# A change to a kernel

A Trainium2 kernel in Tile for eight cores. Each change is traced through the code before it is run; then its result is given, and at the end why.

## The inputs

From the reference program:

~~~python
kernel_name = 'mk_prb_d1_jaxref_r8_49486a'
~~~

The reference program's inputs, by name, type and shape, before any split over the cores:

~~~text
L0_attn_hidden_states: bfloat16 [2, 1024, 512]
L0_attn_up_w: bfloat16 [128, 512]
L0_attn_gate_w: bfloat16 [128, 512]
L0_attn_local_point: bfloat16 [128]
L0_attn_local_approx_output: bfloat16 [512, 128]
L0_attn_fuse_weight: bfloat16 [512, 128, 6]
L0_attn_discount_factor: bfloat16 [6]
L0_attn_ffn_gate_w: bfloat16 [1248, 512]
L0_attn_ffn_up_w: bfloat16 [1248, 512]
L0_attn_ffn_down_w: bfloat16 [512, 1248]
L0_ffn_w_gate: bfloat16 [1376, 512]
L0_ffn_w_up: bfloat16 [1376, 512]
L0_ffn_w_down: bfloat16 [512, 1376]
L0_ffn_s_gate: bfloat16 [1]
L0_ffn_s_up: bfloat16 [1]
L0_ffn_s_down: bfloat16 [1]
~~~

## The kernel

This version passes the check below.

~~~python
import math
from contextlib import ExitStack
import concourse.bass as bass
import concourse.masks as masks
from concourse import mybir
from concourse.libnrt import PhysicalAddress, get_dma_mask_from_physical, logical_to_physical_core_id
AX = ("core_a", "core_b", "hbm")
BF = mybir.dt.bfloat16
F32 = mybir.dt.float32
I16 = mybir.dt.int16
A = mybir.AluOpType
ACTF = mybir.ActivationFunctionType
XAX = mybir.AxisListType.X
ET = mybir.EngineType
H = 512
KT = 4
F1 = 1248
F2 = 1376
CH = 344
S7 = math.sqrt(7.0)
EPS = 1e-5
GROUP = [list(range(8))]
def input_shard_spec():
    return {"L0_attn_hidden_states": (None, AX, None)}
def kernel(tc, ins, outs):
    nc = tc.nc
    out = outs[0]
    x_d = ins["L0_attn_hidden_states"]
    V, S, G, P = nc.vector, nc.scalar, nc.gpsimd, nc.tensor
    def after(later, earlier):
        tc.add_manual_dep(
            later.ins, earlier.ins.name,
            mybir.DependencyInfo(mybir.DependencyClass.Sync, mybir.DependencyReason.DATA),
            reason="order",
        )
    with ExitStack() as es:
        wp = es.enter_context(tc.sbuf_pool(name="wp", bufs=1))
        sp = es.enter_context(tc.sbuf_pool(name="sp", bufs=1))
        rot = es.enter_context(tc.sbuf_pool(name="rot", bufs=3))
        tip = es.enter_context(tc.sbuf_pool(name="tip", bufs=4))
        work = es.enter_context(tc.psum_pool(name="work", bufs=4))
        accp = es.enter_context(tc.psum_pool(name="accp", bufs=2))
        d2p = es.enter_context(tc.psum_pool(name="d2p", bufs=2))
        es.enter_context(tc.manual_schedule(engines={ET.PE, ET.Activation, ET.DVE, ET.SP, ET.Pool}))
        def wt(shape, dt, name):
            return wp.tile(shape, dt, name=name)
        def st(shape, name, dt=F32):
            return sp.tile(shape, dt, name=name)
        SH = F2 * H // 8
        SHF = SH // 128
        xb = wt([128, 2, H], BF, "xb")
        shard = wt([128, 3, SHF], BF, "shard")
        gnat = wt([128, H], BF, "gnat")
        unat = wt([128, H], BF, "unat")
        lnat = wt([128, 4, 128], BF, "lnat")
        fnat = wt([128, 4, 768], BF, "fnat")
        for t in range(2):
            nc.sync.dma_start(out=xb[:, t, :], in_=x_d[t, :, :])
        nc.sync.dma_start(out=gnat[:], in_=ins["L0_attn_gate_w"][:, :])
        def load_shard(eng, pid, i, k):
            eng.dma_start(
                out=shard[:, i, :],
                in_=ins[k][:, :].flatten()[bass.ds(pid * SH, SH)].rearrange("(p f) -> p f", p=128),
            )
        pid_a = S.partition_id()
        pid_s = nc.sync.partition_id()
        load_shard(nc.scalar, pid_a, 0, "L0_ffn_w_gate")
        load_shard(nc.scalar, pid_a, 1, "L0_ffn_w_up")
        load_shard(nc.sync, pid_s, 2, "L0_ffn_w_down")
        nc.sync.dma_start(out=unat[:], in_=ins["L0_attn_up_w"][:, :])
        nc.sync.dma_start(
            out=lnat[:], in_=ins["L0_attn_local_approx_output"].rearrange("(p a) s -> p a s", a=4)
        )
        f_src = ins["L0_attn_fuse_weight"].rearrange("(h p a) s g -> h p a (s g)", h=2, a=2)
        nc.sync.dma_start(out=fnat[:, 0:2, :], in_=f_src[0])
        wz = wt([128, 512], BF, "wz")
        V.memset(wz[:].bitcast(F32), 0.0)
        ones = st([128, 128], "ones")
        V.memset(ones[:], 1.0)
        tb = st([128, 2], "tb")
        S.activation(tb[:, 0:1], ones[:, 0:1], ACTF.Silu)
        ident = st([128, 128], "ident", BF)
        masks.make_identity(nc, ident[:])
        mhalf = st([128, 2], "mhalf")
        G.memset(mhalf[:], -0.5)
        ecst = st([128, 6], "ecst")
        G.memset(ecst[:], math.e)
        lp = st([128, 1], "lp", BF)
        disc = st([128, 6], "disc", BF)
        G.dma_start(out=disc[:], in_=ins["L0_attn_discount_factor"][:].partition_broadcast(128))
        G.dma_start(out=lp[:], in_=ins["L0_attn_local_point"].rearrange("(p o) -> p o", o=1))
        sc3 = st([128, 3], "sc3", BF)
        for i, k in enumerate(("L0_ffn_s_gate", "L0_ffn_s_up", "L0_ffn_s_down")):
            G.dma_start(out=sc3[:, i : i + 1], in_=ins[k][:].partition_broadcast(128))
        warm = work.tile([128, 512], F32, name="warm", tag="w")
        for i in range(10):
            P.matmul(warm[:], lhsT=wz[:, 0:128], rhs=wz[:], start=True, stop=True)
        allp = st([128, 8, 5], "allp")
        with tc.collective(replica_groups=GROUP, shared_outs=[allp[:]], sems=1) as cc:
            stt = st([128, 2, 6], "stt")
            mv = st([128, 2, 2], "mv")
            ve = st([128, 2], "ve")
            rstd = st([128, 2], "rstd")
            rm = st([128, 6], "rm")
            cm = st([128, 6], "cm")
            lpf = st([128, 1], "lpf")
            junk = wt([128, H], BF, "junk")
            junk2 = wt([128, SHF], BF, "junk2")
            part = st([128, 5], "part")
            sa = st([128, 2], "sa")
            xn = wt([128, 2, H], BF, "xn")
            def abs_dev(t):
                S.activation(
                    junk[:], xb[:, t, :], ACTF.Abs, scale=-1.0, bias=mv[:, t, 0:1], accum_out=sa[:, t : t + 1]
                )
            for t in range(2):
                V.bn_stats(out=stt[:, t, :], in_=xb[:, t, :])
                V.bn_aggr(out=mv[:, t, :], in_=stt[:, t, :])
            V.tensor_scalar(rm[:, 0:1], disc[:, 0:1], -1.0, None, A.mult)
            V.tensor_scalar(ve[:], mv[:, :, 1], EPS, None, A.add)
            V.tensor_tensor(rm[:, 1:6], disc[:, 0:5], disc[:, 1:6], A.subtract)
            V.tensor_copy(lpf[:], lp[:])
            G.tensor_tensor(rstd[:], ve[:], mhalf[:], A.pow)
            C0, C1 = 500, 240
            abs_dev(0)
            S.activation(junk2[:, 0:C0], shard[:, 0, 0:C0], ACTF.Abs, accum_out=part[:, 0:1])
            S.activation(junk2[:, 0:C1], shard[:, 1, 0:C1], ACTF.Abs, accum_out=part[:, 1:2])
            S.activation(junk2[:], shard[:, 2, :], ACTF.Abs, accum_out=part[:, 2:3])
            V.tensor_reduce(part[:, 3:4], shard[:, 0, C0:SHF], XAX, A.add, apply_absolute_value=True)
            V.tensor_reduce(part[:, 4:5], shard[:, 1, C1:SHF], XAX, A.add, apply_absolute_value=True)
            for t in range(2):
                done = V.tensor_scalar(
                    xn[:, t, :], xb[:, t, :], mv[:, t, 0:1], rstd[:, t : t + 1], A.subtract, A.mult
                )
            after(nc.sync.dma_start(out=fnat[:, 2:4, :], in_=f_src[1]), done)
            cc.remote_dma_broadcast_einops(allp[:], part[:], remote_sem=cc.sems[0], repeat="R p f -> S p R f")
            cc.wait_inc(cc.sems[0], 16, acquire=[allp[:]])
        G.tensor_tensor(cm[:], ecst[:], rm[:], A.pow)
        def ptile():
            return work.tile([128, KT, 128], BF, name="pt", tag="w")
        xnT = wt([128, KT, 256], BF, "xnT")
        gtT = wt([128, KT, 128], BF, "gtT")
        upT = wt([128, KT, 128], BF, "upT")
        fT = wt([128, 6, H], BF, "fT")
        laoT = wt([128, H], BF, "laoT")
        fv = fnat[:].rearrange("p a (s g) -> p a g s", g=6)
        def lao_tr():
            pt = ptile()
            for a in range(4):
                P.transpose(pt[:, a, :], lnat[:, a, :], ident[:])
            S.copy(laoT[:].rearrange("s (p a) -> s a p", a=4), pt[:])
        def fuse_tr(h, g):
            pt = ptile()
            for i in range(4):
                P.transpose(pt[:, i, :], fv[:, 2 * h + i % 2, g + i // 2, :], ident[:])
            S.copy(
                fT[:, g : g + 2, 256 * h : 256 * h + 256].rearrange("s g (p a) -> s g a p", a=2),
                pt[:].rearrange("s (g a) p -> s g a p", a=2),
            )
        def gu_tr(src, dst, eng):
            pt = ptile()
            for k in range(KT):
                P.transpose(pt[:, k, :], src[:, 128 * k : 128 * k + 128], ident[:])
            eng(dst[:], pt[:])
        gu_tr(gnat, gtT, S.copy)
        abs_dev(1)
        for t in range(2):
            pt = ptile()
            for k in range(KT):
                P.transpose(pt[:, k, :], xn[:, t, 128 * k : 128 * k + 128], ident[:])
            V.tensor_copy(xnT[:, :, 128 * t : 128 * t + 128], pt[:])
        gu_tr(unat, upT, V.tensor_copy)
        ga = work.tile([128, 256], F32, name="ga", tag="w")
        ua = work.tile([128, 256], F32, name="ua", tag="w")
        for k in range(KT):
            P.matmul(ga[:], lhsT=gtT[:, k, :], rhs=xnT[:, k, :], start=k == 0, stop=k == KT - 1)
        for k in range(KT):
            P.matmul(ua[:], lhsT=upT[:, k, :], rhs=xnT[:, k, :], start=k == 0, stop=k == KT - 1)
        beta = st([128, 2], "beta")
        qsx = st([128, 2], "qsx")
        tot = st([128, 5], "tot")
        dl = wt([128, 256], F32, "dl")
        V.scalar_tensor_tensor(beta[:], sa[:], 1.0 / H, rstd[:], A.mult, A.mult)
        V.tensor_scalar(dl[:], ga[:], lpf[:], None, A.subtract)
        V.tensor_scalar(qsx[:], beta[:], EPS, None, A.add)
        V.reciprocal(qsx[:], qsx[:])
        f1g = wt([128, KT, F1], BF, "f1g")
        f1u = wt([128, KT, F1], BF, "f1u")
        f1d = wt([128, 10, H], BF, "f1d")
        f2g = wt([128, KT, F2], BF, "f2g")
        f2u = wt([128, KT, F2], BF, "f2u")
        f2d = wt([128, 11, H], BF, "f2d")
        qb = wt([128, 2, 1408], BF, "qb")
        qT = wt([128, 2, 11, 128], BF, "qT")
        T = nc.sync.dma_start_transpose
        for a, b in ((0, 688), (688, 1376)):
            for w, k in ((f2g, "L0_ffn_w_gate"), (f2u, "L0_ffn_w_up")):
                T(out=w[:, :, a:b], in_=ins[k][a:b, :])
        for a, b in ((0, 640), (640, 1248)):
            for w, k in ((f1g, "L0_attn_ffn_gate_w"), (f1u, "L0_attn_ffn_up_w")):
                T(out=w[:, :, a:b], in_=ins[k][a:b, :])
        T(out=f2d[:, 0:5, :], in_=ins["L0_ffn_w_down"][:, 0:640])
        T(out=f2d[:, 5:11, :], in_=ins["L0_ffn_w_down"][:, 608:F2])
        dk = wt([128, 256], F32, "dk")
        tm = wt([128, 7, 256], BF, "tm")
        xqi = wt([128, 2, H], I16, "xqi")
        xq = wt([128, 2, H], BF, "xq")
        xqT = wt([128, KT, 256], BF, "xqT")
        wm = st([128, 3], "wm")
        rs = st([128, 3], "rs")
        gcuc = st([128, 2, 2], "gcuc")
        gc, uc = gcuc[:, 0, :], gcuc[:, 1, :]
        auc = st([128, 2], "auc")
        def power(m):
            V.scalar_tensor_tensor(
                tm[:, m + 1, :], tm[:, m, :], cm[:, m : m + 1], (dk if m == 4 else dl)[:], A.mult, A.mult
            )
        S.copy(tm[:, 0, :], ua[:])
        lao_tr()
        V.scalar_tensor_tensor(qsx[:], qsx[:], S7, rstd[:], A.mult, A.mult)
        for t in range(2):
            G.tensor_scalar(xqi[:, t, :], xb[:, t, :], mv[:, t, 0:1], qsx[:, t : t + 1], A.subtract, A.mult)
        power(0)
        V.scalar_tensor_tensor(dk[:], dl[:], -2.5, dl[:], A.is_ge, A.mult)
        power(1)
        V.scalar_tensor_tensor(dk[:], dl[:], 2.5, dk[:], A.is_le, A.mult)
        power(2)
        for g in (0, 2, 4):
            fuse_tr(0, g)
        acc = [accp.tile([128, H], F32, name="acc%d" % t, tag="acc") for t in range(2)]
        def attn(g, lo=0, hi=512):
            for t in range(2):
                w = laoT[:, lo:hi] if g == 0 else fT[:, g - 1, lo:hi]
                P.matmul(acc[t][:, lo:hi], lhsT=tm[:, g, 128 * t : 128 * t + 128], rhs=w, start=g == 0, stop=g == 6)
        attn(0)
        attn(1, 0, 256)
        psw = work.tile([128, 40], F32, name="psw", tag="w")
        P.matmul(psw[:], lhsT=ones[:], rhs=allp[:].rearrange("p r c -> p (r c)"), start=True, stop=True)
        V.tensor_reduce(tot[:], psw[:].rearrange("p (r c) -> p c r", c=5), XAX, A.add)
        power(3)
        V.tensor_scalar(xq[:, 0, :], xqi[:, 0, :], -8.0, 7.0, A.max, A.min)
        V.tensor_tensor(tot[:, 0:2], tot[:, 0:2], tot[:, 3:5], A.add)
        power(4)
        V.tensor_scalar(wm[:], tot[:, 0:3], 1.0 / (F2 * H), None, A.mult)
        power(5)
        V.tensor_scalar(rs[:], wm[:], EPS, None, A.add)
        V.reciprocal(rs[:], rs[:])
        G.tensor_tensor(wm[:], wm[:], sc3[:], A.mult)
        G.tensor_scalar(gc, beta[:], wm[:, 0:1], None, A.mult)
        G.tensor_scalar(uc, beta[:], wm[:, 1:2], None, A.mult)
        d2 = [d2p.tile([128, H], F32, name="d2_0", tag="d2")]
        def ternA(w, i, act=False):
            n = w.shape[1] * w.shape[2]
            tmp = tip.tile([128, 1536], I16, name="ti")
            tv = tmp[:, 0:n].rearrange("p (a b) -> p a b", a=w.shape[1])
            if act:
                S.activation(tv, w, ACTF.Copy, scale=rs[:, i : i + 1])
            else:
                V.tensor_scalar(tv, w, rs[:, i : i + 1], None, A.mult)
            return tv
        def ternB(w, tv):
            V.tensor_scalar(w, tv, -1.0, 1.0, A.max, A.min)
        def tern2(w, i, c, act=(False, False)):
            ws = [w[:, :, CH * j : CH * j + CH] for j in (c, c + 1)]
            tv = [ternA(x, i, y) for x, y in zip(ws, act)]
            for x, y in zip(ws, tv):
                ternB(x, y)
        s2 = wt([128, 2, F2], F32, "s2")
        def f2mm(w, c, t):
            ps = work.tile([128, 512], F32, name="ps2", tag="w")
            for k in range(KT):
                P.matmul(
                    ps[:, 0:CH], lhsT=xqT[:, k, 128 * t : 128 * t + 128], rhs=w[:, k, CH * c : CH * c + CH],
                    start=k == 0, stop=k == KT - 1,
                )
            return ps
        def xq_tr(t):
            pt = ptile()
            for k in range(KT):
                P.transpose(pt[:, k, :], xq[:, t, 128 * k : 128 * k + 128], ident[:])
            S.copy(xqT[:, :, 128 * t : 128 * t + 128], pt[:])
        attn(2, 0, 256)
        fuse_tr(1, 0)
        attn(3, 0, 256)
        fuse_tr(1, 2)
        attn(1, 256, 512)
        attn(2, 256, 512)
        fuse_tr(1, 4)
        attn(4, 0, 256)
        attn(3, 256, 512)
        attn(4, 256, 512)
        xq_tr(0)
        for g in (5, 6):
            attn(g)
        rr = {}
        def gate_relu(c):
            for t in range(2):
                ps = f2mm(f2g, c, t)
                rr[c, t] = rot.tile([128, CH], F32, name="r2", bufs=6)
                S.activation(rr[c, t][:], ps[:, 0:CH], ACTF.Relu, scale=gc[:, t : t + 1])
        def gate_sq(c, pool=False):
            for t in range(2):
                dst, r = s2[:, t, CH * c : CH * c + CH], rr[c, t]
                if pool:
                    G.tensor_tensor(dst, r[:], r[:], A.mult)
                else:
                    S.activation(dst, r[:], ACTF.Square)
        G.memset(qb[:, :, 640:672], 0.0)
        oscl = st([128, 2], "oscl")
        mx = st([128, 2, 4], "mx")
        gam = st([128, 2], "gam")
        qs = st([128, 2], "qs")
        def up(c):
            cs = slice(CH * c, CH * c + CH)
            for t in range(2):
                ps = f2mm(f2u, c, t)
                V.tensor_tensor(s2[:, t, cs], ps[:, 0:CH], s2[:, t, cs], A.mult)
            for t in range(2):
                V.tensor_reduce(mx[:, t, c : c + 1], s2[:, t, cs], XAX, A.max, apply_absolute_value=True)
        g0, g1 = f2g[:, :, 0:CH], f2g[:, :, CH : 2 * CH]
        ti0 = ternA(g0, 0)
        V.tensor_scalar(xq[:, 1, :], xqi[:, 1, :], -8.0, 7.0, A.max, A.min)
        ternB(g0, ti0)
        ti1 = ternA(g1, 0)
        xq_tr(1)
        ternB(g1, ti1)
        gate_relu(0)
        gate_sq(0, pool=True)
        tern2(f2u, 1, 0)
        gate_relu(1)
        gate_sq(1)
        tern2(f2g, 0, 2)
        up(0)
        up(1)
        tern2(f2u, 1, 2, act=(True, True))
        gate_relu(2)
        gate_relu(3)
        gate_sq(2)
        gate_sq(3, pool=True)
        V.scalar_tensor_tensor(auc[:], uc, -1.0, uc, A.mult, A.max)
        up(2)
        up(3)
        V.tensor_reduce(gam[:], mx[:], XAX, A.max)
        V.tensor_tensor(gam[:], gam[:], auc[:], A.mult)
        V.tensor_scalar(qs[:], gam[:], EPS, None, A.add)
        V.reciprocal(qs[:], qs[:])
        V.scalar_tensor_tensor(qs[:], qs[:], 127.0, uc, A.mult, A.mult)
        V.tensor_scalar(oscl[:], gam[:], wm[:, 2:3], 1.0 / 127.0, A.mult, A.mult)
        qi = [rot.tile([128, F2], I16, name="qi") for t in range(2)]
        def quantA(t):
            V.tensor_scalar(qi[t][:], s2[:, t, :], qs[:, t : t + 1], None, A.mult)
        def quantB(t):
            V.tensor_scalar(qb[:, t, 0:640], qi[t][:, 0:640], -128.0, 127.0, A.max, A.min)
            V.tensor_scalar(qb[:, t, 672:1408], qi[t][:, 640:F2], -128.0, 127.0, A.max, A.min)
        accs = [wt([128, H], F32, "accs%d" % t) for t in range(2)]
        h1 = wt([128, 10, 256], BF, "h1")
        fd_src = ins["L0_attn_ffn_down_w"]
        for j in range(10):
            a = 128 * j if j < 5 else 128 * j - 32
            ps = work.tile([128, 512], F32, name="ps1", tag="w")
            for k in range(KT):
                P.matmul(ps[:, 0:256], lhsT=f1g[:, k, a : a + 128], rhs=xnT[:, k, :], start=k == 0, stop=k == KT - 1)
            for k in range(KT):
                P.matmul(ps[:, 256:512], lhsT=f1u[:, k, a : a + 128], rhs=xnT[:, k, :], start=k == 0, stop=k == KT - 1)
            sg = rot.tile([128, 256], F32, name="sg")
            S.activation(sg[:], ps[:, 0:256], ACTF.Silu)
            V.tensor_tensor(h1[:, j, :], ps[:, 256:512], sg[:], A.mult)
            if j == 0:
                quantA(0)
            if j == 1:
                quantB(0)
                S.activation(qi[1][:, 0:688], s2[:, 1, 0:688], ACTF.Copy, scale=qs[:, 1:2])
            if j == 2:
                S.activation(qi[1][:, 688:F2], s2[:, 1, 688:F2], ACTF.Copy, scale=qs[:, 1:2])
            if j == 3:
                quantB(1)
                T(out=qT[:, 0, :, :], in_=qb[:, 0, :])
                T(out=f1d[:, 0:5, :], in_=fd_src[:, 0:640])
                T(out=f1d[:, 5:10, :], in_=fd_src[:, 608:F1])
                T(out=qT[:, 1, :, :], in_=qb[:, 1, :])
            if j in (3, 4):
                V.tensor_tensor(accs[j - 3][:], acc[j - 3][:], xb[:, j - 3, :], A.add)
            if j == 5:
                V.memset(h1[0:32, 5, :], 0.0)
                pend = [ternA(f2d[:, 0:2, :], 2, act=True)]
            if j == 6:
                pend.append(ternA(f2d[:, 2:4, :], 2, act=True))
                ternB(f2d[:, 0:2, :], pend[0])
                pend.append(ternA(f2d[:, 4:5, :], 2))
                ternB(f2d[:, 4:5, :], pend[2])
            if j == 7:
                ternB(f2d[:, 2:4, :], pend[1])
                pend = [ternA(f2d[:, a:b, :], 2) for a, b in ((5, 8), (8, 11))]
                ternB(f2d[:, 5:8, :], pend[0])
            if j == 8:
                ternB(f2d[:, 8:11, :], pend[1])
        pieces = [(0, 0, 256), (0, 256, 512), (1, 0, 256), (1, 256, 512)]
        ev = []
        for i, (t, lo, hi) in enumerate(pieces):
            e = wt([128, 8, hi - lo], BF, "ev%d" % i)
            G.memset(e[:, 1:8, :].bitcast(F32), 0.0)
            ev.append(e)
        fin = [work.tile([128, 256], F32, name="fin%d" % i, tag="w") for i in range(4)]
        def f1down(i, j0, j1):
            t, lo, hi = pieces[i]
            for j in range(j0, j1):
                P.matmul(
                    fin[i][:], lhsT=h1[:, j, 128 * t : 128 * t + 128], rhs=f1d[:, j, lo:hi],
                    start=j == 0, stop=j == 9,
                )
        def ffn2down(dst, t, lo, hi):
            for j in range(11):
                P.matmul(dst, lhsT=qT[:, t, j, :], rhs=f2d[:, j, lo:hi], start=j == 0, stop=j == 10)
        with tc.collective(replica_groups=GROUP, shared_outs=[e[:, 1:8, :] for e in ev], sems=len(pieces)) as cc:
            def send(i):
                e, sem = ev[i], cc.sems[i]
                t, lo, hi = pieces[i]
                for arm in tc.SwitchCoreId([ET.Pool, ET.SP], n=128):
                    lg = int(arm.logical)
                    r = lg % 8
                    mine = arm.pa.phys
                    def phys(rank):
                        return logical_to_physical_core_id(lg - r + rank, arm.node_id_4, trn_type="TRN2")
                    if r != 0:
                        pa = PhysicalAddress.from_phys(phys(0), node_id=arm.node_id_4)
                        cc.remote_dma(
                            e[:, r, :], e[:, 0, :], remote_sem=sem, pid=pa.pnc, routing_id=pa.rid,
                            dma_engine_mask=get_dma_mask_from_physical(mine, phys(0)),
                        )
                    else:
                        nc.sync.dma_start(out=out[t, 0:128, lo:hi], in_=e[:, 0, :])
                        if i == 0:
                            cc.wait_entry_barrier(synchronizes=[x[:, 1:8, :] for x in ev])
                        n = sum(bin(get_dma_mask_from_physical(phys(k), mine)).count("1") for k in range(1, 8))
                        cc.wait_inc(sem, n, acquire=[e[:, 1:8, :]])
                        nc.sync.dma_start(
                            out=out[t, 128:1024, lo:hi].rearrange("(r p) f -> p r f", p=128), in_=e[:, 1:8, :]
                        )
            def combine(src, t, lo, hi):
                V.scalar_tensor_tensor(
                    accs[t][:, lo:hi], src, oscl[:, t : t + 1], accs[t][:, lo:hi], A.mult, A.add
                )
            def finish(i):
                t, lo, hi = pieces[i]
                V.tensor_tensor(ev[i][:, 0, :], fin[i][:], accs[t][:, lo:hi], A.add)
                send(i)
            ffn2down(d2[0][:], 0, 0, 512)
            combine(d2[0][:], 0, 0, 512)
            for i in range(3):
                f1down(i, 0, 5)
            for i in range(2):
                f1down(i, 5, 10)
                finish(i)
            for i in range(2, 4):
                t, lo, hi = pieces[i]
                if i == 3:
                    f1down(i, 0, 5)
                dh = accp.tile([128, 256], F32, name="dh%d" % i, tag="acc")
                ffn2down(dh[:], t, lo, hi)
                combine(dh[:], t, lo, hi)
                f1down(i, 5, 10)
                finish(i)
~~~

## The check

Each version is built for the chip and then run in the instruction-level simulator with its race detector on. The run must end, and the outputs must be finite and agree with the reference within bounds. A version can fail by a data race, a semaphore race, a deadlock, NaN or inf, wrong values, a read of memory that it has not written, or a refusal by the build. The simulator fills memory that was never written with NaN and refuses most reads of bytes that still belong to an earlier tile. Tile gives a tile its slot at its first write; tiles of one tag take their slots in the order in which the code first writes them, while other ready work may be reordered; a deadlock over slots is found when the kernel is built.

## Change 1, to the kernel above

~~~diff
--- before.py
+++ after.py
@@ -89,13 +89,25 @@
         disc = st([128, 6], "disc", BF)
         G.dma_start(out=disc[:], in_=ins["L0_attn_discount_factor"][:].partition_broadcast(128))
         G.dma_start(out=lp[:], in_=ins["L0_attn_local_point"].rearrange("(p o) -> p o", o=1))
-        sc3 = st([128, 3], "sc3", BF)
-        for i, k in enumerate(("L0_ffn_s_gate", "L0_ffn_s_up", "L0_ffn_s_down")):
-            G.dma_start(out=sc3[:, i : i + 1], in_=ins[k][:].partition_broadcast(128))
+        ones_b = st([128, 2], "ones_b", BF)
+        V.memset(ones_b[:], 1.0)
+        def ptile():
+            return work.tile([128, KT, 128], BF, name="pt", tag="w")
+        gtT = wt([128, KT, 128], BF, "gtT")
+        upT = wt([128, KT, 128], BF, "upT")
+        def gu_tr(src, dst, eng):
+            pt = ptile()
+            for k in range(KT):
+                P.transpose(pt[:, k, :], src[:, 128 * k : 128 * k + 128], ident[:])
+            eng(dst[:], pt[:])
         warm = work.tile([128, 512], F32, name="warm", tag="w")
-        for i in range(10):
-            P.matmul(warm[:], lhsT=wz[:, 0:128], rhs=wz[:], start=True, stop=True)
-        allp = st([128, 8, 5], "allp")
+        def warmup(n):
+            for _ in range(n):
+                P.matmul(warm[:], lhsT=wz[:, 0:128], rhs=wz[:], start=True, stop=True)
+        warmup(6)
+        gu_tr(gnat, gtT, S.copy)
+        warmup(2)
+        allp = st([128, 8, 3], "allp")
         with tc.collective(replica_groups=GROUP, shared_outs=[allp[:]], sems=1) as cc:
             stt = st([128, 2, 6], "stt")
             mv = st([128, 2, 2], "mv")
@@ -106,7 +118,9 @@
             lpf = st([128, 1], "lpf")
             junk = wt([128, H], BF, "junk")
             junk2 = wt([128, SHF], BF, "junk2")
-            part = st([128, 5], "part")
+            part = st([128, 3], "part")
+            absw = wt([128, 2, SHF], BF, "absw")
+            pss = d2p.tile([128, 2], F32, name="pss", tag="d2")
             sa = st([128, 2], "sa")
             xn = wt([128, 2, H], BF, "xn")
             def abs_dev(t):
@@ -115,32 +129,39 @@
                 )
             for t in range(2):
                 V.bn_stats(out=stt[:, t, :], in_=xb[:, t, :])
+            for t in range(2):
                 V.bn_aggr(out=mv[:, t, :], in_=stt[:, t, :])
             V.tensor_scalar(rm[:, 0:1], disc[:, 0:1], -1.0, None, A.mult)
             V.tensor_scalar(ve[:], mv[:, :, 1], EPS, None, A.add)
-            V.tensor_tensor(rm[:, 1:6], disc[:, 0:5], disc[:, 1:6], A.subtract)
-            V.tensor_copy(lpf[:], lp[:])
             G.tensor_tensor(rstd[:], ve[:], mhalf[:], A.pow)
-            C0, C1 = 500, 240
             abs_dev(0)
-            S.activation(junk2[:, 0:C0], shard[:, 0, 0:C0], ACTF.Abs, accum_out=part[:, 0:1])
-            S.activation(junk2[:, 0:C1], shard[:, 1, 0:C1], ACTF.Abs, accum_out=part[:, 1:2])
             S.activation(junk2[:], shard[:, 2, :], ACTF.Abs, accum_out=part[:, 2:3])
-            V.tensor_reduce(part[:, 3:4], shard[:, 0, C0:SHF], XAX, A.add, apply_absolute_value=True)
-            V.tensor_reduce(part[:, 4:5], shard[:, 1, C1:SHF], XAX, A.add, apply_absolute_value=True)
+            abs_dev(1)
+            for i in range(2):
+                V.tensor_scalar(absw[:, i, :].bitcast(I16), shard[:, i, :].bitcast(I16), 0x7FFF, None, A.bitwise_and)
+                if i == 0:
+                    V.tensor_tensor(rm[:, 1:6], disc[:, 0:5], disc[:, 1:6], A.subtract)
+                    V.tensor_copy(lpf[:], lp[:])
+                for c in (0, 640, 128, 256, 384, 512):
+                    n = min(128, SHF - c)
+                    P.matmul(
+                        pss[0:n, i : i + 1], lhsT=absw[:, i, c : c + n], rhs=ones_b[:, 0:1],
+                        start=c == 0, stop=c == 512,
+                    )
             for t in range(2):
                 done = V.tensor_scalar(
                     xn[:, t, :], xb[:, t, :], mv[:, t, 0:1], rstd[:, t : t + 1], A.subtract, A.mult
                 )
+                if t == 0:
+                    V.tensor_copy(part[:, 0:2], pss[:])
             after(nc.sync.dma_start(out=fnat[:, 2:4, :], in_=f_src[1]), done)
             cc.remote_dma_broadcast_einops(allp[:], part[:], remote_sem=cc.sems[0], repeat="R p f -> S p R f")
             cc.wait_inc(cc.sems[0], 16, acquire=[allp[:]])
         G.tensor_tensor(cm[:], ecst[:], rm[:], A.pow)
-        def ptile():
-            return work.tile([128, KT, 128], BF, name="pt", tag="w")
+        sc3 = st([128, 3], "sc3", BF)
+        for i, k in enumerate(("L0_ffn_s_gate", "L0_ffn_s_up", "L0_ffn_s_down")):
+            G.dma_start(out=sc3[:, i : i + 1], in_=ins[k][:].partition_broadcast(128))
         xnT = wt([128, KT, 256], BF, "xnT")
-        gtT = wt([128, KT, 128], BF, "gtT")
-        upT = wt([128, KT, 128], BF, "upT")
         fT = wt([128, 6, H], BF, "fT")
         laoT = wt([128, H], BF, "laoT")
         fv = fnat[:].rearrange("p a (s g) -> p a g s", g=6)
@@ -157,19 +178,13 @@
                 fT[:, g : g + 2, 256 * h : 256 * h + 256].rearrange("s g (p a) -> s g a p", a=2),
                 pt[:].rearrange("s (g a) p -> s g a p", a=2),
             )
-        def gu_tr(src, dst, eng):
-            pt = ptile()
-            for k in range(KT):
-                P.transpose(pt[:, k, :], src[:, 128 * k : 128 * k + 128], ident[:])
-            eng(dst[:], pt[:])
-        gu_tr(gnat, gtT, S.copy)
-        abs_dev(1)
         for t in range(2):
             pt = ptile()
             for k in range(KT):
                 P.transpose(pt[:, k, :], xn[:, t, 128 * k : 128 * k + 128], ident[:])
             V.tensor_copy(xnT[:, :, 128 * t : 128 * t + 128], pt[:])
-        gu_tr(unat, upT, V.tensor_copy)
+        gu_tr(unat, upT, S.copy)
+        lao_tr()
         ga = work.tile([128, 256], F32, name="ga", tag="w")
         ua = work.tile([128, 256], F32, name="ua", tag="w")
         for k in range(KT):
@@ -178,7 +193,7 @@
             P.matmul(ua[:], lhsT=upT[:, k, :], rhs=xnT[:, k, :], start=k == 0, stop=k == KT - 1)
         beta = st([128, 2], "beta")
         qsx = st([128, 2], "qsx")
-        tot = st([128, 5], "tot")
+        tot = st([128, 3], "tot")
         dl = wt([128, 256], F32, "dl")
         V.scalar_tensor_tensor(beta[:], sa[:], 1.0 / H, rstd[:], A.mult, A.mult)
         V.tensor_scalar(dl[:], ga[:], lpf[:], None, A.subtract)
@@ -196,11 +211,10 @@
         for a, b in ((0, 688), (688, 1376)):
             for w, k in ((f2g, "L0_ffn_w_gate"), (f2u, "L0_ffn_w_up")):
                 T(out=w[:, :, a:b], in_=ins[k][a:b, :])
+        T(out=f1g[:], in_=ins["L0_attn_ffn_gate_w"][:, :])
         for a, b in ((0, 640), (640, 1248)):
-            for w, k in ((f1g, "L0_attn_ffn_gate_w"), (f1u, "L0_attn_ffn_up_w")):
-                T(out=w[:, :, a:b], in_=ins[k][a:b, :])
-        T(out=f2d[:, 0:5, :], in_=ins["L0_ffn_w_down"][:, 0:640])
-        T(out=f2d[:, 5:11, :], in_=ins["L0_ffn_w_down"][:, 608:F2])
+            T(out=f1u[:, :, a:b], in_=ins["L0_attn_ffn_up_w"][a:b, :])
+        T(out=f1d[:, 0:5, :], in_=ins["L0_attn_ffn_down_w"][:, 0:640])
         dk = wt([128, 256], F32, "dk")
         tm = wt([128, 7, 256], BF, "tm")
         xqi = wt([128, 2, H], I16, "xqi")
@@ -216,17 +230,19 @@
                 tm[:, m + 1, :], tm[:, m, :], cm[:, m : m + 1], (dk if m == 4 else dl)[:], A.mult, A.mult
             )
         S.copy(tm[:, 0, :], ua[:])
-        lao_tr()
         V.scalar_tensor_tensor(qsx[:], qsx[:], S7, rstd[:], A.mult, A.mult)
-        for t in range(2):
-            G.tensor_scalar(xqi[:, t, :], xb[:, t, :], mv[:, t, 0:1], qsx[:, t : t + 1], A.subtract, A.mult)
+        def xq_int(eng, t):
+            eng.tensor_scalar(xqi[:, t, :], xb[:, t, :], mv[:, t, 0:1], qsx[:, t : t + 1], A.subtract, A.mult)
+        keep = wt([128, 256], F32, "keep")
+        S.activation(keep[:], dl[:], ACTF.Abs)
+        xq_int(G, 0)
         power(0)
-        V.scalar_tensor_tensor(dk[:], dl[:], -2.5, dl[:], A.is_ge, A.mult)
         power(1)
-        V.scalar_tensor_tensor(dk[:], dl[:], 2.5, dk[:], A.is_le, A.mult)
         power(2)
-        for g in (0, 2, 4):
-            fuse_tr(0, g)
+        V.scalar_tensor_tensor(dk[:], keep[:], 2.5, dl[:], A.is_le, A.mult)
+        fuse_tr(0, 0)
+        fuse_tr(0, 2)
+        fuse_tr(0, 4)
         acc = [accp.tile([128, H], F32, name="acc%d" % t, tag="acc") for t in range(2)]
         def attn(g, lo=0, hi=512):
             for t in range(2):
@@ -234,17 +250,18 @@
                 P.matmul(acc[t][:, lo:hi], lhsT=tm[:, g, 128 * t : 128 * t + 128], rhs=w, start=g == 0, stop=g == 6)
         attn(0)
         attn(1, 0, 256)
-        psw = work.tile([128, 40], F32, name="psw", tag="w")
+        psw = work.tile([128, 24], F32, name="psw", tag="w")
         P.matmul(psw[:], lhsT=ones[:], rhs=allp[:].rearrange("p r c -> p (r c)"), start=True, stop=True)
-        V.tensor_reduce(tot[:], psw[:].rearrange("p (r c) -> p c r", c=5), XAX, A.add)
+        V.tensor_reduce(tot[:], psw[:].rearrange("p (r c) -> p c r", c=3), XAX, A.add)
         power(3)
+        V.tensor_scalar(wm[:], tot[:], 1.0 / (F2 * H), None, A.mult)
+        power(4)
+        V.tensor_scalar(rs[:], wm[:], EPS, None, A.add)
+        power(5)
+        V.reciprocal(rs[:], rs[:])
+        xq_int(V, 1)
         V.tensor_scalar(xq[:, 0, :], xqi[:, 0, :], -8.0, 7.0, A.max, A.min)
-        V.tensor_tensor(tot[:, 0:2], tot[:, 0:2], tot[:, 3:5], A.add)
-        power(4)
-        V.tensor_scalar(wm[:], tot[:, 0:3], 1.0 / (F2 * H), None, A.mult)
-        power(5)
-        V.tensor_scalar(rs[:], wm[:], EPS, None, A.add)
-        V.reciprocal(rs[:], rs[:])
+        V.tensor_scalar(xq[:, 1, :], xqi[:, 1, :], -8.0, 7.0, A.max, A.min)
         G.tensor_tensor(wm[:], wm[:], sc3[:], A.mult)
         G.tensor_scalar(gc, beta[:], wm[:, 0:1], None, A.mult)
         G.tensor_scalar(uc, beta[:], wm[:, 1:2], None, A.mult)
@@ -319,7 +336,6 @@
                 V.tensor_reduce(mx[:, t, c : c + 1], s2[:, t, cs], XAX, A.max, apply_absolute_value=True)
         g0, g1 = f2g[:, :, 0:CH], f2g[:, :, CH : 2 * CH]
         ti0 = ternA(g0, 0)
-        V.tensor_scalar(xq[:, 1, :], xqi[:, 1, :], -8.0, 7.0, A.max, A.min)
         ternB(g0, ti0)
         ti1 = ternA(g1, 0)
         xq_tr(1)
@@ -354,14 +370,27 @@
             V.tensor_scalar(qb[:, t, 672:1408], qi[t][:, 640:F2], -128.0, 127.0, A.max, A.min)
         accs = [wt([128, H], F32, "accs%d" % t) for t in range(2)]
         h1 = wt([128, 10, 256], BF, "h1")
-        fd_src = ins["L0_attn_ffn_down_w"]
+        ps1 = {}
+        def f1mm(j, half):
+            a = 128 * j if j < 5 else 128 * j - 32
+            if half == 0:
+                pool, tag = (d2p, "d2") if j == 3 else (work, "w")
+                ps1[j] = pool.tile([128, 512], F32, name="ps1", tag=tag)
+            w = (f1g, f1u)[half]
+            for k in range(KT):
+                P.matmul(
+                    ps1[j][:, 256 * half : 256 * half + 256], lhsT=w[:, k, a : a + 128], rhs=xnT[:, k, :],
+                    start=k == 0, stop=k == KT - 1,
+                )
+        for j in range(3):
+            f1mm(j, 0)
         for j in range(10):
-            a = 128 * j if j < 5 else 128 * j - 32
-            ps = work.tile([128, 512], F32, name="ps1", tag="w")
-            for k in range(KT):
-                P.matmul(ps[:, 0:256], lhsT=f1g[:, k, a : a + 128], rhs=xnT[:, k, :], start=k == 0, stop=k == KT - 1)
-            for k in range(KT):
-                P.matmul(ps[:, 256:512], lhsT=f1u[:, k, a : a + 128], rhs=xnT[:, k, :], start=k == 0, stop=k == KT - 1)
+            if j == 0:
+                f1mm(3, 0)
+            elif 4 <= j + 2 < 10:
+                f1mm(j + 2, 0)
+            f1mm(j, 1)
+            ps = ps1[j]
             sg = rot.tile([128, 256], F32, name="sg")
             S.activation(sg[:], ps[:, 0:256], ACTF.Silu)
             V.tensor_tensor(h1[:, j, :], ps[:, 256:512], sg[:], A.mult)
@@ -375,25 +404,14 @@
             if j == 3:
                 quantB(1)
                 T(out=qT[:, 0, :, :], in_=qb[:, 0, :])
-                T(out=f1d[:, 0:5, :], in_=fd_src[:, 0:640])
-                T(out=f1d[:, 5:10, :], in_=fd_src[:, 608:F1])
+                T(out=f2d[:, 0:5, :], in_=ins["L0_ffn_w_down"][:, 0:640])
                 T(out=qT[:, 1, :, :], in_=qb[:, 1, :])
+                T(out=f2d[:, 5:11, :], in_=ins["L0_ffn_w_down"][:, 608:F2])
+                T(out=f1d[:, 5:10, :], in_=ins["L0_attn_ffn_down_w"][:, 608:F1])
             if j in (3, 4):
                 V.tensor_tensor(accs[j - 3][:], acc[j - 3][:], xb[:, j - 3, :], A.add)
             if j == 5:
                 V.memset(h1[0:32, 5, :], 0.0)
-                pend = [ternA(f2d[:, 0:2, :], 2, act=True)]
-            if j == 6:
-                pend.append(ternA(f2d[:, 2:4, :], 2, act=True))
-                ternB(f2d[:, 0:2, :], pend[0])
-                pend.append(ternA(f2d[:, 4:5, :], 2))
-                ternB(f2d[:, 4:5, :], pend[2])
-            if j == 7:
-                ternB(f2d[:, 2:4, :], pend[1])
-                pend = [ternA(f2d[:, a:b, :], 2) for a, b in ((5, 8), (8, 11))]
-                ternB(f2d[:, 5:8, :], pend[0])
-            if j == 8:
-                ternB(f2d[:, 8:11, :], pend[1])
         pieces = [(0, 0, 256), (0, 256, 512), (1, 0, 256), (1, 256, 512)]
         ev = []
         for i, (t, lo, hi) in enumerate(pieces):
@@ -408,8 +426,8 @@
                     fin[i][:], lhsT=h1[:, j, 128 * t : 128 * t + 128], rhs=f1d[:, j, lo:hi],
                     start=j == 0, stop=j == 9,
                 )
-        def ffn2down(dst, t, lo, hi):
-            for j in range(11):
+        def ffn2down(dst, t, lo, hi, j0=0, j1=11):
+            for j in range(j0, j1):
                 P.matmul(dst, lhsT=qT[:, t, j, :], rhs=f2d[:, j, lo:hi], start=j == 0, stop=j == 10)
         with tc.collective(replica_groups=GROUP, shared_outs=[e[:, 1:8, :] for e in ev], sems=len(pieces)) as cc:
             def send(i):
@@ -444,19 +462,28 @@
                 t, lo, hi = pieces[i]
                 V.tensor_tensor(ev[i][:, 0, :], fin[i][:], accs[t][:, lo:hi], A.add)
                 send(i)
-            ffn2down(d2[0][:], 0, 0, 512)
+            dh = {i: accp.tile([128, 256], F32, name="dh%d" % i, tag="acc") for i in (2, 3)}
+            def f2tern(a, b, act=False):
+                return f2d[:, a:b, :], ternA(f2d[:, a:b, :], 2, act=act)
+            q0, q1, q2 = f2tern(0, 2, True), f2tern(2, 3), f2tern(3, 5)
+            for q in (q1, q0, q2):
+                ternB(*q)
+            for i in range(4):
+                f1down(i, 0, 5)
+            ffn2down(d2[0][:], 0, 0, 512, 0, 5)
+            for i in (2, 3):
+                ffn2down(dh[i][:], 1, pieces[i][1], pieces[i][2], 0, 5)
+            q0, q1, q2 = f2tern(5, 7, True), f2tern(7, 9), f2tern(9, 11)
+            for q in (q1, q0, q2):
+                ternB(*q)
+            ffn2down(d2[0][:], 0, 0, 512, 5, 11)
             combine(d2[0][:], 0, 0, 512)
-            for i in range(3):
-                f1down(i, 0, 5)
             for i in range(2):
                 f1down(i, 5, 10)
                 finish(i)
             for i in range(2, 4):
                 t, lo, hi = pieces[i]
-                if i == 3:
-                    f1down(i, 0, 5)
-                dh = accp.tile([128, 256], F32, name="dh%d" % i, tag="acc")
-                ffn2down(dh[:], t, lo, hi)
-                combine(dh[:], t, lo, hi)
+                ffn2down(dh[i][:], t, lo, hi, 5, 11)
+                combine(dh[i][:], t, lo, hi)
                 f1down(i, 5, 10)
                 finish(i)
~~~

### Trace

1. The diff in order.
 - Preamble: `sc3` moves later; `ones_b` is new; `ptile`, `gtT`, `upT` and `gu_tr` move up; warm-up is split 6+2 around the `gnat` transposes; `allp` becomes [128,8,3].
 - First collective: `part` becomes [128,3]; new `absw` and PSUM `pss` (tag "d2"); two weight sums move to V plus PE; `abs_dev(1)` moves up.
 - After it: `sc3` loads on Pool; `upT` copy goes to S; `lao_tr` moves earlier; `tot` becomes width 3.
 - Transposes: `f1g` in one DMA, `f1d[:, 0:5]` early, `f2d` at j==3.
 - Powers: `keep` and one-step `dk`; `xq_int` on G and V; `xq` row 1 earlier; `psw` 24 wide.
 - FFN1: `f1mm` halves, `ps1[3]` in "d2", the rest in "w".
 - Tail: `f2d` ternarised inside the second collective; `dh` tiles created together; `ffn2down` split at j=5.

2. Does `warm` keep its slot across the transposes? "w" has 4 slots: `warm` takes one, the `gnat` `pt` another. Only PE writes `warm`, nothing reads it, and its last write is `warmup(2)`. `ident`, `gnat` and `wz` are written above. This closes.

3. `absw`. SHF = 1376*512/8/128 = 688. V computes `shard.bitcast(I16)` AND 0x7FFF, which clears the bf16 sign bit. The Trainium skill (DVE scalar operands) says bitwise mode passes raw bits and a raw immediate, so the result is exactly |w|. Input and output are both 2-byte and in SBUF.

4. `pss` accumulation. The trips are c=0 (n=128, start), 640 (n=48), 128, 256, 384, 512 (n=128, stop). The c=640 matmul covers partitions 0..47; would the unwritten part of its quadrant go wrong? c=0 already wrote all 128 partitions of the column, so every bit there is set by real data and later adds land correctly. For i=1, the start clears the bank's bits, column 0's included. The PSUM page says bits are cleared, not data, and column 0 receives no further matmul. Both columns survive.

5. The sum's meaning. `pss[p, i]` holds the sum over the 128 shard rows of columns c+p for all c; adding over p gives the whole shard. `part[:, 0:2]` copies it and ACT writes `part[:, 2:3]`, so all three columns are written before the broadcast. `psw` with `ones` sums partitions, 8*3 = 24 columns, reduced with `c=3`. `wm` uses all three of `tot`, so the old add of columns 3:5 is rightly gone.

6. The broadcast still waits for 16. `part` and `allp` keep 128 partitions and only the bytes shrink, 20 to 12 per rank. Nothing shown makes the increment depend on free size.

7. Can V, PE and ACT wait in a circle here? V issues absw0, absw1, xn0, the `pss` copy, xn1. PE's twelve matmuls need only the absw writes and `ones_b`; `rstd` comes from G after `ve`. ACT needs only `mv`, `xb` and `shard`. No back edge exists.

8. `sc3`: its DMAs follow `cm` on Pool; the first read is `G.tensor_tensor(wm...)`, much later and tracked through the tile. `rm[:, 1:6]` and `lpf` are written on V before `cm` and `dl` read them.

9. "w" slots around `lao_tr`: pt xn0, pt xn1, pt unat, pt lao, ga, ua. Each pt is freed by a V or S copy that needs no later PE work. `lnat` was loaded at the top. `ga` is freed by `dl`, `ua` by the `tm` copy; ACT's `keep` waits for `dl` on V, which precedes it.

10. `dk`: (|dl| <= 2.5)*dl equals the two-step mask. Only power(4) reads `dk`, and it follows. `xq_int(V, 1)` writes `xqi[:, 1]` before the clamp to `xq[:, 1]`, which precedes `xq_tr(1)`. `rs` reads `wm` before G rescales it; that hazard is on a tracked tile.

11. Transposes. 1248 = 78*16 rows, so the multiple-of-16 rule holds, and the output [128,4,1248] matches 512 columns. `f1d` parts: 0:640 (5 blocks) and 608:1248 (5 blocks). `f2d`: 5 blocks and 768/128 = 6. The overlap of 32 is cancelled by `h1[0:32, 5]` and `qb[:, :, 640:672]` zeros, both still present. All go on the SP queue, one stream; T(qT) waits for `quantB(0)` and `quantB(1)`, both earlier in V order.

12. FFN1 slots. Before j=0: ps1[0..2] take three "w" slots. j=0: ps1[3] takes a "d2" slot. j=1: none. j=2: ps1[4], and so on to j=7: ps1[9]; j=8 and 9 add none. With j, j+1 and j+2 live, at most three or four are in use, and ps1[j-1] is freed by its S and V reads, which wait for no later tile. Half 1's start in a bank holding half 0: the first half has finished, and only bits are cleared. Silu reads the bank after both halves in code order, and Tile orders same-bank pairs.

13. "d2" order of first writes: `pss`, `ps1[3]`, `d2_0`. Two slots: `d2_0` reuses `pss`'s, freed long ago. `d2_0` being created earlier does not matter, since the slot comes at first write. For "acc": acc0, acc1, dh2, dh3; the first two are freed by the `accs` adds at j=3 and 4.

14. Tail. Four `fin` tiles fill "w" after the ps1 reads, and no later "w" tile appears. `f1down(i, 0, 5)` for all four starts each bank once, and 5..10 adds. `d2_0`, dh2 and dh3 are separate banks with j=0..4 then 5..10: eight banks hold seven groups. Starting at j==0 and stopping at j==10 (j==9 for the `fin` groups) occurs once per group.

15. Ternary pieces: 0:2, 2:3, 3:5, 5:7, 7:9, 9:11 cover 11 blocks; the largest is 1024 elements against 1536. Three `ti` live of four slots; V's order A1, A2, B1, B0, B2 waits on ACT's q0 and, like q0, on a transpose. The second trio reuses freed slots.

16. Space. Large tiles total about 190 KB before the change, and `absw` 2752 plus `keep` 1024 bytes add under 4 KB, well below 208 KiB.

17. Weighing. No fault was met. The riskiest new access is `pss`, accumulated over unequal widths and two columns of one bank; it is closed by `start=c == 0` at full width and by column order. A refusal of the int16 bitwise form or of the long transpose remains a small doubt. The forecast is a pass.

Verdict before the run: it passes the check (chance of passing: 80 in 100).

### Result

The version passed the check.

## Why change 1 passed

A near version read memory that it had not written, or went out of bounds:

~~~text
concourse.bass_interp.WorkerFailure: Worker process crashed during simulation: 3 (exit code 1), 4 (exit code 1), 7 (exit code 1), 8 (exit code 1)
Worker 3 raised RuntimeError: Attempt to read data for sbuf tensor keep_301 (id: 62) accessed memory that's uninitialized
(The other workers' errors are in this exception's `raised`, and on stderr.)
~~~

From that version to this one:

~~~diff
--- before.py
+++ after.py
@@ -235,4 +235,5 @@
             eng.tensor_scalar(xqi[:, t, :], xb[:, t, :], mv[:, t, 0:1], qsx[:, t : t + 1], A.subtract, A.mult)
         keep = wt([128, 256], F32, "keep")
+        S.activation(keep[:], dl[:], ACTF.Abs)
         xq_int(G, 0)
         power(0)
@@ -241,5 +242,4 @@
         V.scalar_tensor_tensor(dk[:], keep[:], 2.5, dl[:], A.is_le, A.mult)
         fuse_tr(0, 0)
-        S.activation(keep[:], dl[:], ACTF.Abs)
         fuse_tr(0, 2)
         fuse_tr(0, 4)
~~~

The easiest place to break is the new `keep` tile. `dk` used to be built from `dl` alone in two V steps; now `V.scalar_tensor_tensor(dk[:], keep[:], 2.5, dl[:], A.is_le, A.mult)` also reads `keep`, whose only writer is `S.activation(keep[:], dl[:], ACTF.Abs)`. Here that line stands directly after the allocation and before `xq_int(G, 0)`, so V's read comes after it in code order and waits for ACT. ACT in turn waits only for `dl`, which V wrote earlier from `ga`, so no circle forms.

In the near version the same activation stood after `fuse_tr(0, 0)`, below the `dk` line. The dependency then runs the wrong way: the write waits for the read, and the read has no earlier writer to wait for. The only edits between the two versions are the placement of that line, and worker 3 reports "sbuf tensor keep_301" read while uninitialized. The message does not name the reading instruction, but the `dk` line is the only line in the code that reads `keep`.

The rule, that a tile read is ordered only after writes placed earlier in the code, comes from the code and the message, not from a skill page.

The trace in hindsight. The forecast was right. Step 9 places the writer ("ACT's `keep` waits for `dl` on V, which precedes it") and step 10 checks the mask, but neither states that the `keep` write stands above the `dk` read, the point that decides the case.

Step 6 is false in "The broadcast still waits for 16": `cc.wait_inc` executes nothing by default; later accesses to `allp`, first the `psw` matmul, wait for the count. The 16 itself is right: eight senders add 2 each with `repeat=`.

The pass settles step 17's doubts about the int16 bitwise form and the long transpose for the build and the simulator only; a chip was not run.

To carry over. When a change adds a scratch tile filled by one engine and read by another, check that the filling line stands above the first read in the code, because a fill placed below it is ordered after the read and leaves the read on unwritten bytes.
